# A change to a kernel

A Trainium2 kernel in raw Bass. Each change is traced through the code before it is run; then its result is given, and at the end why.

## The inputs

From the reference program:

~~~python
kernel_name = 'mk_perceiver_d1_seqx_r2_2d3ca2'
~~~

The reference program's inputs, by name, type and shape:

~~~text
x: float32 [64, 64, 512]
ctx_1024: float32 [64, 512, 512]
mask_1x1xSxS2_bk1: bool [1, 1, 64, 512]
L0_xattn_W_Q: float32 [512, 512]
L0_xattn_W_K: float32 [512, 512]
L0_xattn_W_V: float32 [512, 512]
L0_xattn_W_O: float32 [512, 512]
L0_attn_Wq: float32 [512, 512]
L0_attn_bq: float32 [512]
L0_attn_Wk: float32 [512, 512]
L0_attn_bk: float32 [512]
L0_attn_Wv: float32 [512, 512]
L0_attn_bv: float32 [512]
L0_attn_Wo: float32 [512, 512]
L0_attn_bo: float32 [512]
L0_ffn_W1: float32 [2048, 512]
L0_ffn_b1: float32 [2048]
L0_ffn_W2: float32 [512, 2048]
L0_ffn_b2: float32 [512]
~~~

## The kernel

This version passes the check below. Parts that the changes do not touch are left out, as marked.

~~~python
from collections import namedtuple
from contextlib import ExitStack
import concourse.bass as bass
import concourse.mybir as mybir
F32 = mybir.dt.float32
F32R = mybir.dt.float32r
I32 = mybir.dt.int32
U8 = mybir.dt.uint8
ALU = mybir.AluOpType
ACT = mybir.ActivationFunctionType
AXIS = mybir.AxisListType
P = 128
BATCHES, SEQ, D, KEYS = 64, 64, 512, 512
# ... lines 14 to 17 left out
TOKENS = BATCHES * SEQ
FF = 4 * D
FC = FF // P
# ... lines 21 to 26 left out
def later(u, n):
    return Unit(u.half, u.off + n)
# ... lines 29 to 32 left out
def is_unit(u, n):
    return isinstance(u.half, int) and number(u) == n
def total(u, per_unit, k=0):
    return u.half * (2 * per_unit) + (per_unit * u.off + k)
def total_of_parity(u, per_unit, k=0):
    return u.half * per_unit + (per_unit * (u.off // 2) + k)
def wait(eng, sem, value):
    if not (isinstance(value, int) and value <= 0):
        eng.wait_ge(sem, value)
class Banks:
    def __init__(self, prologue, full, last_but_one, last, banks=2):
# ... lines 44 to 46 left out
    def before(self, u, name=None, kind="full"):
# ... lines 48 to 52 left out
    def at(self, u, name, kind="full"):
# ... lines 54 to 64 left out
def build(nc, x, x_t, ctx, mask, w_cross, w_self, bq, bk, bv, bo, w1, b1, w2, b2,
# ... lines 66 to 69 left out
    with outer:
        def sem(name):
            return outer.enter_context(nc.semaphore(name))
        def sems(name):
            return [sem(f"{name}_{i}") for i in range(2)]
# ... lines 75 to 93 left out
        rstd = sb(outer, "rstd", [P, 4, 1])
        abs_sum = sb(outer, "abs_sum", [P, 2, FC])
# ... lines 96 to 108 left out
        b1_sb = sb(outer, "b1_sb", [P, FC])
# ... lines 110 to 141 left out
        with ExitStack() as st:
            w_raw = sb(st, "ff_w_raw", [P, 2, FC, 512])
# ... lines 144 to 146 left out
        w2_q = sb(f_weights, "w2_ternary", [P, FC, D], F32R)
        with ExitStack() as st:
# ... lines 149 to 157 left out
            sx = sb(st, "self_x", [P, 2, 2, D])
# ... lines 159 to 176 left out
        with ExitStack() as st:
# ... lines 178 to 182 left out
            f_ln_t = sb(st, "ff_blocks_t", [P, 2 * D])
# ... lines 184 to 192 left out
            fxn = [fxn_0, fxn_1]
# ... lines 194 to 197 left out
        const_ready = sem("const_ready")
        mask_in = sem("mask_in")
        mask_step = sem("mask_step")
        mask_counted = sem("mask_counted")
        flag_ready = sem("flag_ready")
        w_in = [sem(f"w_in_{n}") for n in range(4)]
        w_hi_ready = sem("w_hi_ready")
        w_lo_ready = sem("w_lo_ready")
        wq_sum = sem("wq_sum")
        wq_centred = sem("wq_centred")
        class Phase:
            def __init__(self, name):
                s = lambda n: sem(f"{name}_{n}")
                self.x_in = [s(f"x_in_{i}") for i in range(2)]
                self.stats = s("stats")
                self.agg = s("agg")
                self.eps = s("eps")
                self.rstd = s("rstd")
                self.xn = s("xn")
                self.res = s("residual")
# ... lines 218 to 238 left out
                self.at_lo = s("at_lo")
                self.stored = [s(f"stored_{i}") for i in range(2)]
        C = Phase("cross")
        xt_in = sem("xt_in")
        xt_lo = sem("xt_lo")
        ctx_in = sems("ctx_in")
        ctx_hi_ready = sem("ctx_hi_ready")
        ctx_lo_ready = sem("ctx_lo_ready")
        G = Phase("self")
        self_bias_in = sem("self_bias_in")
        sw_in = [sem(f"sw_in_{n}") for n in range(4)]
        sw_hi_ready = [sem(f"sw_hi_ready_{n}") for n in range(4)]
        sw_lo_ready = [sem(f"sw_lo_ready_{n}") for n in range(4)]
        ff_bias_in = sem("ff_bias_in")
        fw_in = sems("fw_in")
        fw_summed = sem("fw_summed")
        fw_abs = sem("fw_abs")
        fw_total = sem("fw_total")
        fw_thresh = sem("fw_thresh")
        fw_neg = sem("fw_neg")
        fw_ready = sem("fw_ready")
        fx_in = sems("fx_in")
        f_stats, f_agg, f_eps, f_rstd, f_xn, f_res = (
            sem("f_stats"), sem("f_agg"), sem("f_eps"), sem("f_rstd"), sem("f_xn"), sem("f_res"))
        f_ln_t_done, f_ln_in = sem("f_ln_t_done"), sem("f_ln_in")
        fxt_hi_ready, fxt_lo_ready = sem("fxt_hi_ready"), sem("fxt_lo_ready")
        h_full, h_relu, h_hi_ready, h_lo_ready = (
            sem("h_full"), sem("h_relu"), sem("h_hi_ready"), sem("h_lo_ready"))
        y_m = sem("y_m")
        last_o_full, last_o_free = sem("last_o_full"), sem("last_o_free")
        cross_o_full, cross_o_free = sem("cross_o_full"), sem("cross_o_free")
        y_full = [sem(f"y_full_{t}") for t in range(4)]
        y_new = [sem(f"y_new_{t}") for t in range(4)]
        f_stored = sems("f_stored")
        def split_products(e, out_ap, pairs, before_last=None):
            n = 0
            last = None
            for s_hi, s_lo, m_hi, m_lo in pairs:
                for a, b in ((s_hi, m_hi), (s_hi, m_lo), (s_lo, m_hi)):
                    if before_last and n == 3 * len(pairs) - 1:
                        before_last()
                    last = nc.tensor.matmul(out_ap, a, b, start=(n == 0),
                                            stop=(n == 3 * len(pairs) - 1))
                    n += 1
            return last
        W_ORDER = (1, 2, 0, 3)
        c_stages = [cv[:, 0].rearrange("p j d -> p (j d)"), cv[:, 1].rearrange("p j d -> p (j d)"),
                    ck_1[:].rearrange("p c j k -> p (c j k)"), c_sp[:]]
        WQ_SUMS = S[:, 512:1024]
# ... lines 288 to 337 left out
        def ln_blocks(xn, blocks):
            return nc.vector.transpose(
                blocks.rearrange("p (j i r) -> p i j r", j=4, r=32),
                xn.rearrange("p t (c j k) -> p (t c) j k", j=4, k=32))
        def ln_gather(e, xn, blocks, done):
            whole = xn.rearrange("p t (a n) -> p t a n", a=4)
            for a in range(4):
                e.dma_start(whole[:, :, a, :], blocks[32 * a:32 * a + 32, :]).then_inc(done, 16)
        S_UNITS, NT = TOKENS // (4 * SEQ), 2
        s_x1 = x1.rearrange("(u t p) d -> u t p d", t=NT, p=P)
        s_x2 = x2.rearrange("(u t p) d -> u t p d", t=NT, p=P)
        def load_self_x(e, v):
            wait(e, G.xn, total(v, NT, -NT))
            wait(e, G.res, total(v, NT, -NT))
            for t in range(NT):
                e.dma_start(sx[:, parity(v), t, :], s_x1[number(v), t]) \
                    .then_inc(G.x_in[parity(v)], 16)
        def self_ln_statistics(e, v):
            wait(e, G.x_in[parity(v)], total_of_parity(v, 16 * NT, 16 * NT))
            for t in range(NT):
                nc.vector.bn_stats(stats[:, t, :], sx[:, parity(v), t, :]).then_inc(G.stats, 1)
        def self_ln_aggregate(e):
            for t in range(NT):
                nc.vector.bn_aggr(mean_var[:, t, :], stats[:, t, :]).then_inc(G.agg, 1)
        def self_ln_normalise(e, v):
            wait(e, G.xt_lo, total(v, 1))
            for t in range(NT):
                wait(e, G.rstd, total(v, NT, t + 1))
                nc.vector.tensor_scalar(sxn[:, t, :], sx[:, parity(v), t, :],
                                        mean_var[:, t, 0:1], rstd[:, t, :],
                                        ALU.subtract, ALU.mult).then_inc(G.xn, 1)
        def self_residuals(e, v):
            wait(e, G.x_in[parity(v)], total_of_parity(v, 16 * NT, 16 * NT))
            wait(e, G.stored[parity(v)], total_of_parity(v, 16 * NT))
            for t in range(NT):
                e.tensor_tensor(sres[:, parity(v), t, :], sx[:, parity(v), t, :], bo_sb[:],
                                ALU.add).then_inc(G.res, 1)
# ... lines 375 to 379 left out
        def self_ln_transpose(e, v):
            wait(e, G.xn, total(v, NT, NT))
            wait(e, G.ln_in, total(v, 64))
            ln_blocks(sxn[:], s_ln_t[:]).then_inc(G.ln_t, 1)
        def self_ln_gather(e, v):
            wait(e, G.ln_t, total(v, 1, 1))
            ln_gather(e, sxn[:], s_ln_t, G.ln_in)
# ... lines 387 to 413 left out
        def self_divide(e, u, t):
            wait(e, G.p_ready, total(u, NT, t + 1))
            nc.vector.reduce_sum(row_sum[:], by_block(s_p).rearrange("p j g k -> p g j k"),
                                 AXIS.XY).then_inc(G.p_sum, 1)
            wait(e, G.p_sum, total(u, NT, t + 1))
            nc.vector.reciprocal(row_scale[:], row_sum[:]).then_inc(G.p_scale, 1)
            wait(e, G.p_scale, total(u, NT, t + 1))
            nc.vector.tensor_tensor(
                by_block(s_p), by_block(s_p),
                row_scale[:].unsqueeze(1).unsqueeze(3).to_broadcast([P, 4, HEADS, 16]),
                ALU.mult).then_inc(G.p_norm, 1)
        def self_probs_blocks(e, u, t):
            wait(e, G.p_norm, total(u, NT, t + 1))
            wait(e, G.pt_in[1 - t], total(u, 64, 64 * t))
            blocks = lambda a: a[:].rearrange("p (m k) -> p m k", k=32)
            nc.vector.transpose(blocks(s_blocks), blocks(s_p)).then_inc(G.p_t, 1)
# ... lines 430 to 453 left out
        def self_qk_copy(bank, half, name):
            n = int(name[1])
            dst, bias = (sq_t, bq_sb) if name[0] == "Q" else (sk_t, bk_sb)
            for i in range(2):
                to, of = dst[:, half, 2 * n + i, :, :], PJ[bank][:, 256 * i:256 * i + 256]
                if name[0] == "K":
                    to = to.rearrange("p b (j k) -> p b j k", k=16)
                    of = of.rearrange("p (b k j) -> p b j k", b=4, k=16)
                else:
                    to = to.rearrange("p b s -> p (b s)")
                last = nc.scalar.activation(to, of, ACT.Identity,
                                            bias=bias[:, 2 * n + i:2 * n + i + 1])
            return last
        def self_k1_copy(bank, half):
            for i in range(2):
                last = nc.vector.tensor_scalar(
                    sk_t[:, half, 2 + i, :, :].rearrange("p b (j k) -> p b j k", k=16),
                    PJ[bank][:, 256 * i:256 * i + 256]
                    .rearrange("p (b k j) -> p b j k", b=4, k=16), bk_sb[:, 2 + i:3 + i], None, ALU.add)
            return last
# ... lines 474 to 479 stand in the diff
                self.units = BATCHES // self.b
                self.tokens = self.b * SEQ
                self.nt = max(1, self.b // 2)
                self.tp = min(P, self.tokens)
                two = self.nt == 2
                full = (["K0", "K1", "K2", "K3", "V0", "V1", "V2"]
                        + ["O0"] * two + ["Q0", "Q1", "V3", f"O{self.nt - 1}"])
                self.banks = Banks(
                    [f"K{i}" for i in range(4)] + [f"V{i}" for i in range(4)] + ["Q0", "Q1"],
                    full, full,
                    ["k0", "k1", "q0", "q1", "v0", "v1"] + ["O0"] * two, 4 if two else 2)
                self.batch = (lambda q: q) if kt == 1 else (lambda q: 0)
                self.slot = ((lambda pair: (pair % 2) * 4 + pair // 2) if kt == 1 else
                             (lambda pair: pair % 2))
                self.x = x.rearrange("(u t p) d -> u t p d", t=self.nt, p=self.tp)
                self.x1 = x1.rearrange("(u t p) d -> u t p d", t=self.nt, p=self.tp)
                self.x_t = x_t.rearrange("(u b) p n -> u b p n", b=self.b)
                self.ctx = (ctx.rearrange("(u b) k p n -> u b k p n", b=self.b)[:, :, 3]
                            if kt == 1 else ctx)
                self.attended_t = lambda t: PV[:, t, 0:DC * self.tp].rearrange("p (c s) -> p c s", c=DC)
                self.tile_of = (lambda q: q // 2) if two else (lambda q: 0)
        def cross_sync(e, K):
# ... lines 502 to 526 left out
            def store_previous(u, kind):
                if not is_unit(u, 0):
                    store(later(u, -1), K.nt - 1, "last_but_one" if kind == "last" else "full")
            def next_x(u):
                if is_unit(u, 0):
# ... lines 532 to 603 left out
        def cross_pe(e, K):
# ... lines 605 to 702 left out
            def step(u, kind):
                more, ahead = kind != "last", kind == "full"
                v = later(u, 1)
                if is_unit(u, 0):
# ... lines 707 to 712 left out
                def previous_output():
                    if is_unit(u, 0):
# ... lines 715 to 770 left out
        def cross_act(e, K):
# ... lines 772 to 820 left out
                    return
                exponentials(u, 0)
                keys_out(u, v, 0)
                exponentials(u, 1)
                keys_out(u, v, 1)
                x_hi(v)
                keys_out(u, v, 2)
                if ahead:
                    split_ctx(later(u, 2))
                exponentials(u, 2)
                keys_out(u, v, 3)
                if K.nt == 2:
                    a_hi(u, 0)
                exponentials(u, 3)
                if not ahead:
                    self_x_hi(e, S_FIRST)
                    self_w_hi(e, 1)
                queries_out(u, 0)
                queries_out(u, 1)
                a_hi(u, K.nt - 1)
            def last_step(u):
# ... lines 842 to 847 stand in the diff
                exponentials(u, 2)
                self_qk_out(u, "Q1")
                if K.nt == 2:
# ... lines 851 to 857 stand in the diff
                a_hi(u, K.nt - 1)
            first = Unit(0, 0)
            split_ctx(first)
            cross_w_hi(e, 1)
            keys_out(None, first, 0)
            keys_out(None, first, 1)
            x_hi(first)
            keys_out(None, first, 2)
            keys_out(None, first, 3)
            cross_w_hi(e, 2)
            cross_w_hi(e, 3)
            queries_out(None, 0)
            queries_out(None, 1)
            split_ctx(later(first, 1))
            run_steps(e, K.units, step)
        def cross_dve(e, K):
            def full(u, name, kind="full"):
                bank, before = K.banks.at(u, name, kind)
                wait(e, C.pj_full[bank], before + 1)
                return bank
            def ln_statistics(v):
# ... lines 879 to 882 left out
            def ln_aggregate(v):
                for t in range(K.nt):
                    nc.vector.bn_aggr(mean_var[0:K.tp, t, :], stats[0:K.tp, t, :]) \
                        .then_inc(C.agg, 1)
# ... lines 887 to 891 left out
            def a_lo(u, t):
                wait(e, C.at_hi, total(u, K.nt, t + 1))
                nc.vector.tensor_tensor(cat_lo[:, :, 0:K.tp], K.attended_t(t),
                                        cat_hi[:, :, 0:K.tp].bitcast(F32),
                                        ALU.subtract).then_inc(C.at_lo, 1)
# ... lines 897 to 901 left out
            def maxima(u, q):
# ... lines 903 to 913 left out
                if q == 0:
                    wait(e, C.rstd, total(u, 4, 4))
# ... lines 916 to 939 left out
            def step(u, kind):
# ... lines 941 to 949 left out
                if not is_unit(u, 0):
# ... lines 951 to 964 left out
                if K.nt == 2:
                    a_lo(u, 0)
# ... lines 967 to 969 left out
                if not ahead:
                    e.wait_ge(G.rstd, NT)
# ... lines 972 to 983 left out
                a_lo(u, K.nt - 1)
                values_out(u, v, 3)
            def self_statistics(w, scaled):
                e.wait_ge(C.rstd, 4 * scaled)
                self_ln_statistics(e, w)
                e.wait_ge(G.stats, total(w, NT, NT))
                self_ln_aggregate(e)
            def self_values_out(u, t):
                bank = full(u, f"v{t}", "last")
                self_v_copy(bank, 0, t).then_inc(C.pj_free[bank], 1)
            def last_step(u):
                maxima(u, 0)
                maxima(u, 1)
                divide(u, 0)
                probs_blocks(u, 0)
                self_statistics(S_SECOND, K.units)
                self_w_lo(nc.vector, 0)
                residual(later(u, -1), K.nt - 1, "last_but_one")
                divide(u, 1)
                probs_blocks(u, 1)
                maxima(u, 2)
                bank = full(u, "k1", "last")
                e.wait_ge(self_bias_in, 80)
                self_k1_copy(bank, 0).then_inc(C.pj_free[bank], 1)
# ... lines 1008 to 1017 stand in the diff
                self_values_out(u, 1)
                self_x_lo(e, S_SECOND)
                if K.nt == 2:
                    residual(u, 0, "last")
                self_maxima(e, S_FIRST, 0)
                self_divide(e, S_FIRST, 0)
                a_lo(u, K.nt - 1)
                self_probs_blocks(e, S_FIRST, 0)
                e.wait_ge(cross_o_full, 1)
                nc.vector.tensor_tensor(cx[parity(u)][0:K.tp, K.nt - 1, :],
                                        CROSS_LAST_O[0:K.tp, :],
                                        cx[parity(u)][0:K.tp, K.nt - 1, :], ALU.add) \
                    .then_inc(cross_o_free, 1)
            first = Unit(0, 0)
            split_ctx(first)
            ln_statistics(first)
            e.wait_ge(C.stats, K.nt)
            ln_aggregate(first)
            cross_w_lo(e, 1)
            x_lo(first)
# ... lines 1038 to 1047 left out
        def rstd_of(e, agg, eps, done, v, per, rows):
            for t in range(per):
                wait(e, agg, total(v, per, t + 1))
                e.tensor_tensor(var_eps[0:rows, t, :], mean_var[0:rows, t, 1:2], ln_eps[0:rows, :],
                                ALU.add).then_inc(eps, 1)
                wait(e, eps, total(v, per, t + 1))
                e.tensor_tensor(rstd[0:rows, t, :], var_eps[0:rows, t, :], minus_half[0:rows, :],
                                ALU.pow).then_inc(done, 1)
        def cross_pool(e, K):
            def logit_scales(v):
                wait(e, C.agg, total(v, K.nt, K.nt))
                both = lambda col: col[0:K.tp, :].to_broadcast([K.tp, K.nt])
                var = var_eps[0:K.tp, 0:K.nt, :].rearrange("p t o -> p (t o)")
                e.tensor_tensor(var, mean_var[0:K.tp, 0:K.nt, 1:2].rearrange("p t o -> p (t o)"),
                                both(ln_eps), ALU.add).then_inc(C.eps, 1)
                wait(e, C.eps, total(v, 2, 1))
                e.tensor_tensor(var, var, both(dk_col), ALU.mult).then_inc(C.eps, 1)
                wait(e, C.eps, total(v, 2, 2))
                for dst in range(2):
                    for src in range(2):
                        k = src if K.nt == 2 else 0
                        rows = slice(SEQ * k, SEQ * k + SEQ)
                        e.tensor_tensor(
                            logit_scale[SEQ * dst:SEQ * dst + SEQ, parity(v), src:src + 2 * K.nt - 1:2],
                            var[rows, :], minus_half[rows, :].to_broadcast([SEQ, K.nt]),
                            ALU.pow).then_inc(C.rstd, 1)
            def step(u, kind):
                if kind == "last_but_one":
                    rstd_of(e, G.agg, G.eps, G.rstd, S_FIRST, NT, P)
                if kind != "last":
                    logit_scales(later(u, 1))
                if kind == "last":
                    rstd_of(e, G.agg, G.eps, G.rstd, S_SECOND, NT, P)
# ... lines 1081 to 1085 left out
        F_UNITS, FT, LEAD = TOKENS // (4 * P), 4, 2
        f_x2 = x2.rearrange("(u t p) d -> u t p d", t=FT, p=P)
        f_out = out.rearrange("(u t p) d -> u t p d", t=FT, p=P)
        W_SUMS = PV[:, 0, 0:2]
        by_row_tile = [
            (w_raw[:, 0].rearrange("p k n -> p (k n)").rearrange("p (c m n) -> p m c n", c=DC, n=P),
             w1_q[:].rearrange("p c (m n) -> p m c n", n=P)),
            (w_raw[:, 1].rearrange("p m (c n) -> p m c n", n=P),
             w2_q[:].rearrange("p m (c n) -> p m c n", n=P))]
        def ternary(e, w, m, waits):
            raw, quantised = by_row_tile[w]
            below = f_scratch[:].rearrange("p (c n) -> p c n", c=DC)
            wait(e, fw_ready, waits(w))
            nc.vector.tensor_scalar(below, raw[:, m], thresh[:, 1, w:w + 1], None,
                                    ALU.is_lt).then_inc(fw_neg, 1)
            wait(e, fw_neg, waits(w + 1))
            nc.vector.scalar_tensor_tensor(quantised[:, m], raw[:, m], thresh[:, 0, w:w + 1], below,
                                           ALU.is_gt, ALU.subtract).then_inc(fw_ready, 1)
        TERNARY_EARLY = S_UNITS - 4
        def ff_ln_statistics(e, v):
            wait(e, fx_in[parity(v)], total_of_parity(v, 16 * FT, 16 * FT))
            for t in range(FT):
                nc.vector.bn_stats(stats[:, t, :], fx[:, parity(v), t, :]).then_inc(f_stats, 1)
        def ff_ln_aggregate(e):
            for t in range(FT):
                nc.vector.bn_aggr(mean_var[:, t, :], stats[:, t, :]).then_inc(f_agg, 1)
        def ff_ln_normalise(e, v, t):
            wait(e, f_rstd, total(v, FT, t + 1))
            wait(e, fxt_lo_ready, total(v, 2, t // 2 - 1))
# ... lines 1115 to 1127 stand in the diff
            nc.scalar.activation(fxt_hi[parity(v)][:, :, n], fx_chunks[n], ACT.Copy).then_inc(fxt_hi_ready, 1)
        def ff_x_lo(e, v, n):
            wait(e, fxt_hi_ready, total(v, 2, n + 1))
            nc.vector.tensor_tensor(fxt_lo[parity(v)][:, :, n], fx_chunks[n],
                                    fxt_hi[parity(v)][:, :, n].bitcast(F32), ALU.subtract).then_inc(fxt_lo_ready, 1)
        def ff_hidden_products(v, m):
            cols = slice(m * P, m * P + P)
            for c in range(DC):
                for x_t in (fxt_hi, fxt_lo):
                    last = nc.tensor.matmul(PJ[m % 2][:], w1_q[:, c, cols],
                                            x_t[parity(v)][:, c].rearrange("p n a r -> p (n a r)"),
                                            start=(c == 0 and x_t is fxt_hi),
                                            stop=(c == DC - 1 and x_t is fxt_lo))
            return last
        def ff_relu(e, v, m):
            wait(e, h_full, total(v, FC, m + 1))
            wait(e, h_lo_ready, total(v, FC, m - 1))
            nc.scalar.activation(h_raw[:, m % 2, :], PJ[m % 2][:], ACT.Relu,
                                 bias=b1_sb[:, m:m + 1]).then_inc(h_relu, 1)
        def ff_split_hidden(e, v, m):
            wait(e, h_relu, total(v, FC, m + 1))
            nc.vector.tensor_copy(h_hi[m % 4], h_raw[:, m % 2, :]).then_inc(h_hi_ready, 1)
            wait(e, h_hi_ready, total(v, FC, m + 1))
            nc.vector.tensor_tensor(h_lo[m % 4], h_raw[:, m % 2, :],
                                    h_hi[m % 4].bitcast(F32), ALU.subtract).then_inc(h_lo_ready, 1)
        LAST_TILE, ALL_TILES = Cross(1), Cross(KEY_TILES)
        block = outer.enter_context(nc.Block())
        s_full_uses = ["Q0", "Q1", "K0", "K1", "V0", "V1", "O0", "O1"]
        SB = Banks([], s_full_uses, ["Q0", "Q1", "K0", "K1", "O0", "O1"],
                   ["V0", "V1", "H0", "H1", "O0"], 4)
        F_FIRST = Unit(0, 0)
        by_batch = lambda a: a[:].rearrange("p c (b s) -> p b c s", s=SEQ)
        s_attended_t = lambda t: (PV[:, :, 256 * t:256 * t + 256]
                                  .rearrange("p b (c s) -> p b c s", s=SEQ))
        def self_sync(e):
# ... lines 1163 to 1170 stand in the diff
                if kind == "full":
                    self_ln_gather(e, later(u, 2))
                if kind == "last_but_one":
                    for i in range(2):
                        e.wait_ge(G.stored[i], 16 * NT * (S_UNITS // 2 - 2))
                    for n, name in ((0, "Q1"), (1, "K1")):
                        bank, before = SB.at(u, name, kind)
                        e.wait_ge(G.pj_free[bank], before + 1)
                        for t in range(FT):
                            e.dma_start(fx[:, n, t, :], f_x2[n, t]).then_inc(fx_in[n], 16)
                if kind == "last":
                    e.wait_ge(G.res, NT * S_UNITS)
                    e.dma_start(b2_sb[:], b2.unsqueeze(0).to_broadcast([P, D])) \
# ... lines 1184 to 1190 stand in the diff
            def store(u, t, kind):
                if kind == "last" and t == 1:
                    e.wait_ge(last_o_free, 1)
                else:
                    bank, before = SB.at(u, f"O{t}", kind)
                    wait(e, G.pj_free[bank], before + 1)
                e.dma_start(s_x2[number(u), t], sres[:, parity(u), t, :]) \
                    .then_inc(G.stored[parity(u)], 16)
            e.dma_start(w_raw[:, 1].rearrange("p k n -> p (k n)"), w2).then_inc(fw_in[1], 16)
            run_steps(e, S_UNITS, step)
            for i in range(2):
                e.wait_ge(G.stored[i], 16 * NT * S_UNITS // 2)
        def self_pe(e):
            def begin(u, name, kind="full"):
                bank, before = SB.at(u, name, kind)
                wait(e, G.pj_free[bank], before)
                return bank
            def qk_proj(u, name, w, kind="full", before_last=None):
                bank = begin(u, name, kind)
                if name == "Q0":
                    wait(e, G.xt_lo, total(later(u, 1), 1, 1))
                self_qk_products(e, bank, int(name[1]), w, before_last).then_inc(G.pj_full[bank], 1)
# ... lines 1213 to 1221 left out
            def attend_waits(u, t):
                wait(e, G.at_lo, total(u, NT, t - 1))
                if is_unit(u, 0) and t == 0:
# ... lines 1225 to 1247 left out
            def ff_hidden(m):
                ff_hidden_products(F_FIRST, m).then_inc(h_full, 1)
            def last_step(u):
# ... lines 1251 to 1255 left out
                e.wait_ge(G.res, NT * S_UNITS)
                bank, uses = SB.at(before, "O0", "last_but_one")
                e.wait_ge(G.pj_free[bank], uses + 1)
                ff_hidden(0)
                attend_waits(u, 0)
                attend(u, 0)
                bank, uses = SB.at(before, "O1", "last_but_one")
                e.wait_ge(G.pj_free[bank], uses + 1)
                ff_hidden(1)
                o_proj(u, 0, "last")
                attend_waits(u, 1)
                attend(u, 1)
                e.wait_ge(G.at_lo, NT * S_UNITS)
                o_products(LAST_O).then_inc(last_o_full, 1)
                for name in ("V1", "O0"):
                    bank, uses = SB.at(u, name, "last")
                    e.wait_ge(G.pj_free[bank], uses + 1)
            def step(u, kind):
                if kind == "last":
                    last_step(u)
                    return
                if not is_unit(u, 0):
                    keys_ready(later(u, -1), "full")
                    scores(u, 0)
                    o_proj(later(u, -1), 1, "full")
                    qk_proj(u, "Q0", 0, kind)
                    qk_proj(u, "Q1", 0, kind)
                    scores(u, 1)
                qk_proj(u, "K0", 1, kind)
                qk_proj(u, "K1", 1, kind, lambda: attend_waits(u, 0))
                attend(u, 0)
                if kind == "full":
                    v_proj(u, 0, kind)
                    v_proj(u, 1, kind)
                    if is_unit(u, 0):
                        e.wait_ge(sw_lo_ready[3], 1)
                    o_proj(u, 0, kind, lambda: attend_waits(u, 1))
                    attend(u, 1)
                else:
                    last = later(u, 1)
                    keys_ready(u, kind)
                    scores(last, 0)
                    v_proj(last, 0, "last")
                    o_proj(u, 0, kind)
                    v_proj(last, 1, "last")
                    attend_waits(u, 1)
                    attend(u, 1)
                if is_unit(u, 1):
                    e.wait_ge(fw_abs, 1)
                    nc.tensor.matmul(W_SUMS, ones[:], abs_total[:], start=True, stop=True) \
                        .then_inc(fw_total, 1)
                    e.wait_ge(fw_thresh, 1)
            run_steps(e, S_UNITS, step)
        def self_act(e):
            def full(u, name, kind="full"):
                bank, before = SB.at(u, name, kind)
                wait(e, G.pj_full[bank], before + 1)
                return bank
            def x_hi(u, v):
                full(u, "V1")
                self_x_hi(e, v)
            def a_hi(u, t, kind):
                if t:
                    full(u, "O0", kind)
                elif not is_unit(u, 0):
                    full(later(u, -1), "O1", "last_but_one" if kind == "last" else "full")
                wait(e, G.pv_done, total(u, NT, t + 1))
                nc.scalar.activation(by_batch(sat_hi), s_attended_t(t), ACT.Copy) \
                    .then_inc(G.at_hi, 1)
            def qk_out(u, v, name, kind="full"):
                bank = full(u, name, kind)
                self_qk_copy(bank, parity(v), name).then_inc(G.pj_free[bank], 1)
            def magnitudes(u, first, last):
                if not (is_unit(u, 0) or is_unit(u, 1)):
# ... lines 1330 to 1344 stand in the diff
                a_hi(u, 1, "last")
            def step(u, kind):
                v = later(u, 1)
                if kind == "last":
                    last_step(u)
                    return
                if not is_unit(u, 0):
                    self_exponentials(e, u, 0)
                magnitudes(u, 0, 3)
                qk_out(u, v, "Q0", kind)
                qk_out(u, v, "Q1", kind)
                magnitudes(u, 3, 6)
                self_exponentials(e, u, 1)
                qk_out(u, v, "K0", kind)
                qk_out(u, v, "K1", kind)
                if is_unit(u, 0):
                    self_w_hi(e, 3)
                a_hi(u, 0, kind)
                magnitudes(u, 6, 12)
                if kind == "full":
                    x_hi(u, later(u, 2))
# ... lines 1366 to 1368 left out
                a_hi(u, 1, kind)
            run_steps(e, S_UNITS, step)
        def self_dve(e):
            def full(u, name, kind="full"):
                bank, before = SB.at(u, name, kind)
                wait(e, G.pj_full[bank], before + 1)
                return bank
            def a_lo(u, t):
                wait(e, G.at_hi, total(u, NT, t + 1))
                nc.vector.tensor_tensor(by_batch(sat_lo), s_attended_t(t),
                                        by_batch(sat_hi).bitcast(F32), ALU.subtract) \
                    .then_inc(G.at_lo, 1)
            def values_out(u, v, t):
                bank = full(u, f"V{t}") if u is not None else full(v, f"V{t}", "last")
                self_v_copy(bank, parity(v), t).then_inc(G.pj_free[bank], 1)
            def residual(u, t, kind):
                bank = full(u, f"O{t}", kind)
                if t == 0:
                    wait(e, G.res, total(u, NT, NT))
                nc.vector.tensor_tensor(sres[:, parity(u), t, :], PJ[bank][:],
                                        sres[:, parity(u), t, :], ALU.add) \
# ... lines 1390 to 1401 stand in the diff
                ff_split_hidden(e, F_FIRST, 0)
                residual(u, 0, "last")
                ff_split_hidden(e, F_FIRST, 1)
                a_lo(u, 1)
                e.wait_ge(last_o_full, 1)
                nc.vector.tensor_tensor(sres[:, parity(u), 1, :], LAST_O, sres[:, parity(u), 1, :],
                                        ALU.add).then_inc(last_o_free, 1)
            def last_but_one_step(u):
                last = later(u, 1)
                self_maxima(e, u, 0)
                self_divide(e, u, 0)
# ... lines 1413 to 1432 stand in the diff
                    last_step(u)
                    return
                if kind == "last_but_one":
                    last_but_one_step(u)
                    return
                if not is_unit(u, 0):
                    self_maxima(e, u, 0)
                self_ln_statistics(e, w)
                wait(e, G.stats, total(w, NT, NT))
                if not is_unit(u, 0):
                    self_divide(e, u, 0)
                self_ln_aggregate(e)
                if not is_unit(u, 0):
                    self_probs_blocks(e, u, 0)
                    residual(later(u, -1), 1, "full")
                self_maxima(e, u, 1)
                self_ln_normalise(e, w)
                self_ln_transpose(e, w)
                self_divide(e, u, 1)
                self_probs_blocks(e, u, 1)
                a_lo(u, 0)
                values_out(u, v, 0)
                if not isinstance(u.half, int):
                    for n in range(2):
                        ternary(e, n, number(u) - 2, lambda k: total(u, 2, k - 4))
                values_out(u, v, 1)
                self_x_lo(e, w)
                residual(u, 0, kind)
                a_lo(u, 1)
                if is_unit(u, 1):
                    e.wait_ge(fw_summed, 2 * FC)
                    nc.vector.reduce_sum(abs_total[:], abs_sum[:], AXIS.X).then_inc(fw_abs, 1)
                    e.wait_ge(fw_total, 1)
                    nc.vector.tensor_scalar(thresh[:, 0, :], W_SUMS, 0.5 / (D * FF),
                                            0.5 * QUANT_EPS, ALU.mult, ALU.add) \
                        .then_inc(fw_thresh, 1)
                    e.wait_ge(fw_thresh, 1)
                    nc.vector.tensor_scalar(thresh[:, 1, :], thresh[:, 0, :], -1.0, None, ALU.mult) \
                        .then_inc(fw_thresh, 1)
                    e.wait_ge(fw_thresh, 2)
# ... lines 1473 to 1482 stand in the diff
                    rstd_of(e, f_agg, f_eps, f_rstd, F_FIRST, FT, P)
            run_steps(e, S_UNITS, step)
        def ff_sync(e):
            def step(u, kind):
                if kind == "full":
                    w = later(u, 2)
                    wait(e, f_xn, total(u, FT, FT))
                    wait(e, f_res, total(u, FT, FT))
                    for t in range(FT):
                        e.dma_start(fx[:, parity(w), t, :], f_x2[number(w), t]) \
                            .then_inc(fx_in[parity(w)], 16)
                if kind != "last":
                    for n in range(2):
                        ff_ln_gather(e, later(u, 1), n)
                for t in range(FT):
                    wait(e, y_new[t], total(u, 1, 1))
                    e.dma_start(f_out[number(u), t], fres[:, parity(u), t, :]) \
                        .then_inc(f_stored[parity(u)], 16)
            run_steps(e, F_UNITS, step)
            for i in range(2):
                e.wait_ge(f_stored[i], 16 * FT * F_UNITS // 2)
        def ff_pe(e):
            def hidden(v, m):
                wait(e, h_relu, total(v, FC, m - 1))
                if m == 0:
                    wait(e, fxt_lo_ready, total(v, 2, 2))
                if is_unit(v, 0) and m >= TERNARY_EARLY:
                    e.wait_ge(fw_ready, 2 * m + 1)
                ff_hidden_products(v, m).then_inc(h_full, 1)
            def contract(u, m):
                wait(e, h_lo_ready, total(u, FC, m + 1))
                if is_unit(u, 0) and m >= TERNARY_EARLY:
                    e.wait_ge(fw_ready, 2 * m + 2)
                for t in range(FT):
# ... lines 1517 to 1521 left out
                    last = nc.tensor.matmul(YB[t], h_lo[m % 4][:, rows], w2_q[:, m, :],
                                            start=False, stop=(m == FC - 1))
                    if m == FC - 1:
                        last.then_inc(y_full[t], 1)
                    elif t == FT - 1:
                        last.then_inc(y_m, 1)
            def step(u, kind):
                v, more = later(u, 1), kind != "last"
                for m in range(FC):
                    if m + LEAD < FC:
                        hidden(u, m + LEAD)
                    elif more:
                        hidden(v, m + LEAD - FC)
                    contract(u, m)
            run_steps(e, F_UNITS, step)
        def ff_act(e):
            def step(u, kind):
                v, more = later(u, 1), kind != "last"
                for m in range(FC):
                    if m + LEAD < FC:
                        ff_relu(e, u, m + LEAD)
                    elif more:
                        ff_relu(e, v, m + LEAD - FC)
                    if more and m in (5, 10):
                        ff_x_hi(e, v, m // 5 - 1)
            run_steps(e, F_UNITS, step)
        def ff_dve(e):
            def step(u, kind):
                v, more = later(u, 1), kind != "last"
                for m in range(FC):
                    if more and m == 1:
                        wait(e, f_stats, total(v, FT, FT))
                    if m + LEAD < FC:
                        ff_split_hidden(e, u, m + LEAD)
                    elif more:
                        ff_split_hidden(e, v, m + LEAD - FC)
                    if is_unit(u, 0) and 1 <= m <= 2 * (FC - TERNARY_EARLY):
                        n = 2 * TERNARY_EARLY + m - 1
                        ternary(e, n % 2, n // 2, lambda k: n - n % 2 + k)
                    if more:
# ... lines 1562 to 1565 left out
                        if m in (2, 3, 4, 5):
                            ff_ln_normalise(e, v, m - 2)
                        if m in (3, 6):
                            ff_ln_transpose(e, v, m // 3 - 1)
                        if m in (5, 10):
                            ff_x_lo(e, v, m // 5 - 1)
                for t in range(FT):
                    wait(e, y_full[t], total(u, 1, 1))
                    if t == 0:
                        wait(e, f_res, total(u, FT, FT))
# ... lines 1576 to 1579 left out
        def ff_pool(e):
            def residuals(v):
                wait(e, fx_in[parity(v)], total_of_parity(v, 16 * FT, 16 * FT))
                wait(e, f_stored[parity(v)], total_of_parity(v, 16 * FT))
                for t in range(FT):
                    e.tensor_tensor(fres[:, parity(v), t, :], fx[:, parity(v), t, :], b2_sb[:],
                                    ALU.add).then_inc(f_res, 1)
            def step(u, kind):
                if kind != "last":
                    rstd_of(e, f_agg, f_eps, f_rstd, later(u, 1), FT, P)
# ... lines 1590 to 1681 left out
def kernel(x, ctx_1024, mask_1x1xSxS2_bk1, L0_xattn_W_Q, L0_xattn_W_K, L0_xattn_W_V, L0_xattn_W_O,
# ... lines 1683 to 1690 left out
    arrays = {
# ... lines 1692 to 1704 left out
        "w1": interleaved(a(L0_ffn_W1)),
        "b1": np.ascontiguousarray(a(L0_ffn_b1).reshape(FC, P).T),
# ... lines 1707 to 1717 left out
~~~

## The check

Each version is built for the chip and then run in the instruction-level simulator with its race detector on. The run must end, and the outputs must be finite and agree with the reference within bounds. A version can fail by a data race, a semaphore race, a deadlock, NaN or inf, wrong values, a read of memory that it has not written, or a refusal by the build. The simulator fills memory that was never written with NaN and refuses most reads of bytes that still belong to an earlier tile.

## Change 1, to the kernel above

~~~diff
--- before.py
+++ after.py
@@ -474,6 +474,7 @@
         def self_v_copy(bank, half, t):
             return nc.vector.tensor_tensor(sv[:, half, t, :], PJ[bank][:], bv_sb[:], ALU.add)
         CROSS_FILLER, PE_FILLER = 0, 0
+        W1_EARLY = 14
         class Cross:
             def __init__(self, kt):
                 self.kt, self.b = kt, 4 // kt
@@ -842,6 +843,8 @@
                 exponentials(u, 0)
                 self_w_hi(e, 0)
                 self_qk_out(u, "K0")
+                e.dma_start(w_raw[:, 0, 0:W1_EARLY].rearrange("p k n -> p (k n)"),
+                            w1[:, 0:512 * W1_EARLY]).then_inc(fw_in[0], 16)
                 exponentials(u, 1)
                 self_w_hi(e, 2)
                 self_qk_out(u, "Q0")
@@ -851,7 +854,8 @@
                     a_hi(u, 0)
                 exponentials(u, 3)
                 e.wait_ge(C.stored[0], 16 * K.nt * K.units // 2)
-                e.dma_start(w_raw[:, 0].rearrange("p k n -> p (k n)"), w1).then_inc(fw_in[0], 16)
+                e.dma_start(w_raw[:, 0, W1_EARLY:FC].rearrange("p k n -> p (k n)"),
+                            w1[:, 512 * W1_EARLY:]).then_inc(fw_in[0], 16)
                 full(u, "v1", "last")
                 self_x_hi(e, S_SECOND)
                 self_exponentials(e, S_FIRST, 0)
@@ -1008,10 +1012,10 @@
                 self_ln_normalise(e, S_SECOND)
                 self_ln_transpose(e, S_SECOND)
                 maxima(u, 3)
+                if K.nt == 2:
+                    a_lo(u, 0)
                 divide(u, 2)
                 probs_blocks(u, 2)
-                if K.nt == 2:
-                    a_lo(u, 0)
                 self_values_out(u, 0)
                 divide(u, 3)
                 probs_blocks(u, 3)
@@ -1115,13 +1119,18 @@
             nc.vector.tensor_scalar(fxn[t // 2][:, t % 2, :], fx[:, parity(v), t, :],
                                     mean_var[:, t, 0:1], rstd[:, t, :],
                                     ALU.subtract, ALU.mult).then_inc(f_xn, 1)
+        def ff_blocks(v, n):
+            return sx[:, 0].rearrange("p t d -> p (t d)") if is_unit(v, 0) and n else f_ln_t[:]
         def ff_ln_transpose(e, v, n):
             wait(e, f_xn, total(v, FT, 2 * n + 2))
-            wait(e, f_ln_in, total(v, 128, 64 * n))
-            ln_blocks(fxn[n][:], f_ln_t[:]).then_inc(f_ln_t_done, 1)
+            if is_unit(v, 0) and n:
+                e.wait_ge(G.res, NT * (S_UNITS - 1))
+            else:
+                wait(e, f_ln_in, total(v, 128, 64 * n))
+            ln_blocks(fxn[n][:], ff_blocks(v, n)).then_inc(f_ln_t_done, 1)
         def ff_ln_gather(e, v, n):
             wait(e, f_ln_t_done, total(v, 2, n + 1))
-            ln_gather(e, fxn[n][:], f_ln_t, f_ln_in)
+            ln_gather(e, fxn[n][:], ff_blocks(v, n), f_ln_in)
         fx_chunks = [xn[:].rearrange("p t (a c r) -> p c (t a) r", a=4, r=32) for xn in fxn]
         def ff_x_hi(e, v, n):
             wait(e, f_ln_in, total(v, 128, 64 * n + 64))
@@ -1163,8 +1172,6 @@
             def step(u, kind):
                 if kind == "full" and not is_unit(u, 0):
                     load_self_x(e, later(u, 2))
-                if kind == "last":
-                    ff_ln_gather(e, F_FIRST, 1)
                 if not is_unit(u, 0):
                     self_probs_gather(e, u, 0)
                     store(later(u, -1), 1, "last_but_one" if kind == "last" else "full")
@@ -1184,7 +1191,8 @@
                         .then_inc(ff_bias_in, 16)
                 self_probs_gather(e, u, 1)
                 if kind == "last_but_one":
-                    ff_ln_gather(e, F_FIRST, 0)
+                    for n in range(2):
+                        ff_ln_gather(e, F_FIRST, n)
                 store(u, 0, kind)
                 if kind == "last":
                     store(u, 1, kind)
@@ -1330,15 +1338,15 @@
                     return
                 w = u.off
                 if first == 0:
-                    e.wait_ge(fw_in[w], 16)
+                    e.wait_ge(fw_in[w], (32, 16)[w])
                 for n in range(first, last):
                     wait(e, fw_summed, w * FC + n)
                     nc.scalar.activation(f_scratch[:], w_raw[:, w, n, :], ACT.Abs,
                                          accum_out=abs_sum[:, w, n:n + 1]).then_inc(fw_summed, 1)
             def last_step(u):
                 ff_x_hi(e, F_FIRST, 0)
+                ff_x_hi(e, F_FIRST, 1)
                 self_exponentials(e, u, 1)
-                ff_x_hi(e, F_FIRST, 1)
                 ff_relu(e, F_FIRST, 0)
                 a_hi(u, 0, "last")
                 ff_relu(e, F_FIRST, 1)
@@ -1390,12 +1398,11 @@
                     .then_inc(G.pj_free[bank], 1)
             def last_step(u):
                 self_maxima(e, u, 1)
-                ff_ln_transpose(e, F_FIRST, 1)
+                ff_x_lo(e, F_FIRST, 0)
+                ff_x_lo(e, F_FIRST, 1)
                 self_divide(e, u, 0)
                 self_probs_blocks(e, u, 0)
-                ff_x_lo(e, F_FIRST, 0)
                 residual(later(u, -1), 1, "last_but_one")
-                ff_x_lo(e, F_FIRST, 1)
                 self_divide(e, u, 1)
                 self_probs_blocks(e, u, 1)
                 a_lo(u, 0)
@@ -1413,20 +1420,21 @@
                 self_probs_blocks(e, u, 0)
                 residual(later(u, -1), 1, "full")
                 self_maxima(e, u, 1)
+                self_divide(e, u, 1)
+                self_probs_blocks(e, u, 1)
+                a_lo(u, 0)
                 ff_ln_statistics(e, F_FIRST)
                 e.wait_ge(f_stats, FT)
                 ff_ln_aggregate(e)
-                self_divide(e, u, 1)
-                self_probs_blocks(e, u, 1)
-                a_lo(u, 0)
                 self_maxima(e, last, 0)
-                for t in range(FT):
-                    ff_ln_normalise(e, F_FIRST, t)
-                ff_ln_transpose(e, F_FIRST, 0)
+                for n in range(2):
+                    for t in range(2 * n, 2 * n + 2):
+                        ff_ln_normalise(e, F_FIRST, t)
+                    ff_ln_transpose(e, F_FIRST, n)
+                a_lo(u, 1)
                 values_out(None, last, 0)
                 residual(u, 0, "last_but_one")
                 values_out(None, last, 1)
-                a_lo(u, 1)
             def step(u, kind):
                 v, w = later(u, 1), later(u, 2)
                 if kind == "last":
@@ -1473,10 +1481,10 @@
             run_steps(e, S_UNITS, step)
         def self_pool(e):
             def step(u, kind):
+                if kind == "full":
+                    rstd_of(e, G.agg, G.eps, G.rstd, later(u, 2), NT, P)
                 if kind != "last":
                     self_residuals(e, later(u, 1))
-                if kind == "full":
-                    rstd_of(e, G.agg, G.eps, G.rstd, later(u, 2), NT, P)
                 if is_unit(u, 0):
                     self_w_lo(e, 3)
                 if kind == "last_but_one":
~~~

### Trace

1. Inventory of the hunks.
   - `W1_EARLY = 14`, a new constant.
   - Cross ACT `last_step`: a DMA of `w1[:, 0:7168]` into `w_raw[:, 0, 0:14]`, `fw_in[0]` +16, moved before `exponentials(u, 1)`. The remaining 1024 columns go to `w_raw[:, 0, 14:16]` after the `C.stored[0]` wait, another +16.
   - Cross DVE `last_step`: `a_lo(u, 0)` moves ahead of `divide(u, 2)`.
   - `ff_blocks`: for F_FIRST with n = 1, blocks go to `sx[:, 0]` instead of `f_ln_t`. That transpose waits on `G.res` instead of `f_ln_in`.
   - `self_sync`: both F_FIRST gathers now sit in the last_but_one step.
   - `magnitudes`: `fw_in[0]` wait becomes 32.
   - Self ACT and DVE `last_step`: `ff_x_hi` and `ff_x_lo` for n = 1 move earlier.
   - DVE last_but_one: divide, probs and `a_lo(u, 0)` move ahead of the FF statistics; both halves are normalised and transposed; `a_lo(u, 1)` moves ahead of the values.
   - `self_pool`: `rstd_of` moves before `self_residuals`.

2. Early `w1` load. Shapes agree: 14 × 512 = 7168 columns, then 1024, totalling FC × 512 = 8192. `fw_in[0]` gets 16 + 16, and the printed reader for w = 0 waits 32, the sum of both, so neither DMA can stand in for the other. What lies beneath the first 14 chunks of `w_raw` is in left-out allocation lines. The old wait on `C.stored[0]` stays for the last two chunks. Whether the first 14 are free at that point cannot be read here.

3. Cross `a_lo(u, 0)` ahead of `divide(u, 2)`. It waits `C.at_hi` from ACT's `a_hi(u, 0)`, which follows `exponentials(u, 2)` and `self_qk_out(u, "Q1")`. Does ACT need DVE's `divide(u, 2)` for that? `exponentials(u, 2)` follows `maxima(u, 2)`, which DVE issues earlier. Tile 0 holds batches 0 and 1, whose divide and probs come earlier too. PE's order in that step is left out, so nothing further is claimed; no cycle shows in the printed lines.

4. Pool order. In step u, `rstd_of(u+2)` needs the DVE aggregate of unit u+2, made in DVE step u. `self_residuals(u+1)` is then read by DVE `residual(u+1, 0)` in step u+1. At u = 13: `rstd_of(15)`, then the residuals of 14. No DVE line in step u before `self_ln_aggregate` needs residuals of u+1, so there is no loop. Sync's load of unit u+2 needs `G.res` ≥ 2(u+1), the residuals of unit u, made in pool step u−1. That also closes.

5. New scratch `sx[:, 0]`. S_UNITS = 4096/256 = 16 and NT = 2. Units of parity 0 end at 14. Its readers are `self_ln_normalise` (DVE itself, step 12) and `self_residuals(14)` on Pool. The wait `G.res` ≥ 2 × 15 = 30 covers residuals through unit 14. The last load, unit 15, goes to `sx[:, 1]`. Size: 2 × 512 = 1024 fp32 per partition, equal to `f_ln_t`. The overwrite of `sx[:, 0]` is ordered by that wait as far as self-phase readers go. Overlap with FF tiles is in left-out lines.

6. The removed wait. Formerly `ff_ln_transpose(F_FIRST, 1)` waited `f_ln_in` ≥ 64, so gather 0 was complete before transpose 1 ran, and gather 1 waits `f_ln_t_done` ≥ 2. That wait did two jobs: it protected `f_ln_t`, and it kept gather 1's increments off `f_ln_in` until gather 0's had all arrived. The first job is replaced by the new buffer. What replaces the second?

7. Tracing `f_ln_in` in step 14. Sync: `f_ln_t_done` ≥ 1, then four DMAs of +16 for n = 0; `f_ln_t_done` ≥ 2, then four DMAs of +16 for n = 1, on the same `f_ln_in`. DVE between the transposes: `ff_ln_normalise` for t = 2 and 3, waiting `f_rstd` ≥ 3 and 4 and `fxt_lo_ready` ≥ 0, which is skipped as nonpositive. Then the transpose waits `f_xn` ≥ 4 and `G.res` ≥ 30. Pool's `f_rstd` depends on `f_agg` and `f_eps`. None of these looks at `f_ln_in`, so all eight DMAs may be in flight together.

8. The reader: ACT `last_step` begins with `ff_x_hi(F_FIRST, 0)`, waiting `f_ln_in` ≥ 64, out of 128 now obtainable. For example 48 from three gather-0 DMAs plus 16 from a gather-1 DMA, or mixed partial increments, meet it while part of `fxn[0]` is unwritten. Does issuing on one queue order them? The Trainium skill's DMA page says completion is not FIFO per issuing engine, and that two in-flight DMAs sharing one semaphore let a later one's early completions fill the earlier one's count. Sync queue order does not close this.

9. Does some other line hold ACT until gather 0 is in? ACT's preceding printed work in step 14 is `a_hi(u, 1, kind)`, behind `pv_done` and the O0 bank, which involve probabilities and not `f_ln_in`. Sync's following `store(u, 0)` waits `pj_free` only. The steady FF phase still has the `f_ln_in` wait in its transpose, since `is_unit(v, 0) and n` is false there. So F_FIRST is the only exposed use.

10. Remaining last_but_one order. `a_lo(14, 1)` ahead of `values_out` needs PE `attend(14, 1)`, preceded by `v_proj(last, 1)`. With four banks taken in list order, V0 and V1 follow K0 and K1, both freed by ACT `qk_out`, so DVE's later values are not needed. `f_rstd` needs Pool past `self_residuals(15)`, whose `G.stored[1]` ≥ 224 is met by sync's `store(13, 1)` before the gathers. `ff_x_lo` twice in the last step follows ACT's two `ff_x_hi`, which open ACT's step. No deadlock shows.

11. Weighing. The early `w1` load and the FF aliases rest partly on unseen layout. The `f_ln_in` wait of 64, which increments of either gather can now meet, stands in printed lines and needs no particular timing for a detector to see it as unordered. Stale `fxn[0]` data would be its consequence. The forecast is a semaphore race at ACT's `ff_x_hi(F_FIRST, 0)`.

Verdict before the run: it fails with a semaphore race (chance of passing: 10 in 100).

### Result

The version failed with a semaphore race.

~~~text
SemaphoreRace: Activation (I-2649) waits for semaphore $228 f_ln_in >= 64, which can be met by SP (I-1013) (incremented it to 16), SP (I-1014) (incremented it to 32), SP (I-1015) (incremented it to 48), SP (I-1016) (incremented it to 64) and also by SP (I-1018) (incremented it to 80), SP (I-1019) (incremented it to 96), SP (I-1020) (incremented it to 112), SP (I-1021) (incremented it to 128): on hardware the wait may pass after either.
~~~

## Trying a fix

Steps 6 to 8 found it: SP I-1013 to I-1016 are gather 0, I-1018 to I-1021 gather 1, and Activation I-2649 waits `f_ln_in` >= 64. Counting all 128 for F_FIRST repairs this while leaving both gathers in flight; a Sync wait between them would serialise them.

~~~diff
--- before.py
+++ after.py
@@ -1134,5 +1134,5 @@
         fx_chunks = [xn[:].rearrange("p t (a c r) -> p c (t a) r", a=4, r=32) for xn in fxn]
         def ff_x_hi(e, v, n):
-            wait(e, f_ln_in, total(v, 128, 64 * n + 64))
+            wait(e, f_ln_in, total(v, 128, 128 if is_unit(v, 0) else 64 * n + 64))
             nc.scalar.activation(fxt_hi[parity(v)][:, :, n], fx_chunks[n], ACT.Copy).then_inc(fxt_hi_ready, 1)
         def ff_x_lo(e, v, n):
~~~

All eight DMAs of F_FIRST add exactly 128, so no subset can meet the new wait, and unit 1's gathers follow a transpose that waits for 128. Sync issues both gathers before anything that needs this wait, so no cycle appears. The risk left is a second fault in the left-out layout: the early `w1` load, `sx[:, 0]`, or the earlier writes of `fxt_hi` and `fxt_lo`. That risk is moderate. Chance of passing: 77 in 100.

The patched version passed the check.

The run confirms that a count of 128 for F_FIRST removes the race; the patched version was not run on a chip. The patch cures the fault and keeps both gathers in flight. It gives up the overlap of `ff_x_hi(F_FIRST, 0)` with gather 1, which is more order than that copy needs. A semaphore for each half, mended at the `f_ln_in` declaration and its uses, would keep it. The moved hunks were not tested alone.

## Why change 1 failed

The deciding rule is on the Trainium skill's DMA page: completion is not FIFO per issuing engine, and a later DMA's increments on a shared semaphore can fill an earlier one's count. Before the change, `wait(e, f_ln_in, total(v, 128, 64 * n))` in `ff_ln_transpose` held the second gather back until the first had landed. By that page a chip could be harmed: `fxn[0]` could be read before all of it is written (not run).

The trace in hindsight. Steps 6 to 8 decided it, and they hold. Step 9 rightly confined the exposure to F_FIRST.

Step 5's list of the readers of `sx[:, 0]` omits `self_ln_statistics`, which runs on DVE before `self_ln_normalise`, so nothing turns on it.

Steps 2, 3 and 5 left doubts on left-out lines: the memory under the first 14 chunks of `w_raw`, PE's cross order and FF overlap with `sx[:, 0]`. Step 10 leans on the left-out body of `Banks.at`. The patched version keeps the early `w1` load, the moved `a_lo` and the `sx[:, 0]` blocks, so the simulator found no fault there; the chip was not run.

To carry over. When a wait is dropped because a DMA's source gets its own buffer, check whether that wait also kept a later DMA's increments off a shared completion semaphore. If so, give the transfers separate semaphores, make every reader that waits for the earlier count wait for the full count of both, or order the later transfer again after the earlier one's completion.
